# Keep the router phase's transposed activation tiles in DRAM and reload them for the projections, in place of transposing again on TensorE

A Trainium2 kernel in raw Bass, reviewed for correctness before it was run.

## The reference

~~~python
import numpy as np
import jax
import jax.numpy as jnp
def _softmax(x, axis=-1):
    return jax.nn.softmax(x, axis=axis)
def _gelu(x):
    return jax.nn.gelu(x, approximate=True)
def _silu(x):
    return jax.nn.silu(x)
def _sigmoid(x):
    return jax.nn.sigmoid(x)
def _layernorm(x, axis=-1, eps=1e-05):
    m = jnp.mean(x, axis=axis, keepdims=True)
    v = jnp.var(x, axis=axis, keepdims=True)
    return (x - m) / jnp.sqrt(v + eps)
def _scatter_add(tgt, idx, src, axis=0):
    return tgt.at[idx].add(src)
def _segment_sum(src, seg, n):
    return jax.ops.segment_sum(src, seg, n)
kernel_name = 'mk_prb_d1_jaxref_r2_31404b'
def setup_inputs(seed: int=0):
    np.random.seed(seed)
    _w = jnp.asarray
    def _L0_attn_setup():
        import jax, jax.numpy as jnp
        import numpy as np
        D_MODEL = 1024
        NHEAD = 16
        LN_EPS = 1e-05
        key = jax.random.key(seed)
        ks = jax.random.split(key, 6)
        scale = 1.0 / np.sqrt(D_MODEL)
        return {'x': jax.random.normal(ks[0], (4, 2048, D_MODEL), dtype=jnp.float32), 'Wq': jax.random.normal(ks[1], (D_MODEL, D_MODEL), dtype=jnp.float32) * scale, 'Wv': jax.random.normal(ks[2], (D_MODEL, D_MODEL), dtype=jnp.float32) * scale, 'Wg': jax.random.normal(ks[3], (D_MODEL, D_MODEL), dtype=jnp.float32) * scale, 'Wo': jax.random.normal(ks[4], (D_MODEL, D_MODEL), dtype=jnp.float32) * scale, 'beta': jnp.full((NHEAD,), -0.2, dtype=jnp.float32), 'ln_g': jnp.ones((D_MODEL,), dtype=jnp.float32), 'ln_b': jnp.zeros((D_MODEL,), dtype=jnp.float32)}
    _L0_attn_in = _L0_attn_setup()
    def _L0_ffn_setup():
        import jax, jax.numpy as jnp
        import numpy as np
        B, S, D = (1, 512, 1024)
        E, K, F = (64, 8, 384)
        C = 128
        def _moe(x, router_w, w1, v1, w2):
            T = x.shape[0]
            logits = x @ router_w.T
            probs = jax.nn.softmax(logits, axis=-1)
            wts, idx = jax.lax.top_k(probs, K)
            wts = wts / jnp.sum(wts, axis=-1, keepdims=True)
            R = T * K
            e_flat = idx.reshape(-1)
            tok = jnp.arange(R) // K
            order = jnp.argsort(e_flat)
            e_s, tok_s = (e_flat[order], tok[order])
            w_s = wts.reshape(-1)[order]
            counts = jnp.bincount(e_flat, length=E)
            starts = jnp.cumsum(counts) - counts
            pos = jnp.arange(R) - starts[e_s]
            valid = pos < C
            pos_c = jnp.minimum(pos, C - 1)
            xg = jnp.zeros((E, C, D), x.dtype).at[e_s, pos_c].add(jnp.where(valid[:, None], x[tok_s], 0.0))
            h = jax.nn.silu(jnp.einsum('ecd,efd->ecf', xg, w1)) * jnp.einsum('ecd,efd->ecf', xg, v1)
            y = jnp.einsum('ecf,efd->ecd', h, w2)
            yr = y[e_s, pos_c] * jnp.where(valid, w_s, 0.0)[:, None]
            return jnp.zeros((T, D), x.dtype).at[tok_s].add(yr)
        key = jax.random.key(seed)
        k0, k1, k2, k3, k4 = jax.random.split(key, 5)
        return {'hidden_states': jax.random.normal(k0, (B, S, D), jnp.float32), 'router_w': jax.random.normal(k1, (E, D), jnp.float32) * 0.02, 'w1': jax.random.normal(k2, (E, F, D), jnp.float32) * 0.02, 'v1': jax.random.normal(k3, (E, F, D), jnp.float32) * 0.02, 'w2': jax.random.normal(k4, (E, F, D), jnp.float32) * 0.02}
    _L0_ffn_in = _L0_ffn_setup()
    _d = {'L0_attn_x': _L0_attn_in['x'], 'L0_attn_Wq': _L0_attn_in['Wq'], 'L0_attn_Wv': _L0_attn_in['Wv'], 'L0_attn_Wg': _L0_attn_in['Wg'], 'L0_attn_Wo': _L0_attn_in['Wo'], 'L0_attn_beta': _L0_attn_in['beta'], 'L0_attn_ln_g': _L0_attn_in['ln_g'], 'L0_attn_ln_b': _L0_attn_in['ln_b'], 'L0_ffn_router_w': _L0_ffn_in['router_w'], 'L0_ffn_w1': _L0_ffn_in['w1'], 'L0_ffn_v1': _L0_ffn_in['v1'], 'L0_ffn_w2': _L0_ffn_in['w2']}
    _x0 = _d['L0_attn_x']
    _d['L0_attn_x'] = jax.random.normal(jax.random.fold_in(jax.random.key(seed), 1), (4, 1024, 1024), dtype=_x0.dtype)
    del _x0
    return _d
def reference(L0_attn_x, L0_attn_Wq, L0_attn_Wv, L0_attn_Wg, L0_attn_Wo, L0_attn_beta, L0_attn_ln_g, L0_attn_ln_b, L0_ffn_router_w, L0_ffn_w1, L0_ffn_v1, L0_ffn_w2):
    def _L0_attn_ref(x, Wq, Wv, Wg, Wo, beta, ln_g, ln_b):
        import jax, jax.numpy as jnp
        import numpy as np
        D_MODEL = 1024
        NHEAD = 16
        LN_EPS = 1e-05
        B, S, D = x.shape
        H = NHEAD
        Dh = D // H
        q = (x @ Wq).reshape(B, S, H, Dh)
        v = (x @ Wv).reshape(B, S, H, Dh)
        lam = jax.nn.sigmoid(beta)[None, :, None]
        v_t = jnp.moveaxis(v, 1, 0)
        def step(prev, vt):
            new = lam * prev + vt
            return (new, new)
        _, rest = jax.lax.scan(step, v_t[0], v_t[1:])
        states = jnp.concatenate([v_t[:1], rest], axis=0)
        states = jnp.moveaxis(states, 0, 1)
        y = (q * states).reshape(B, S, D)
        mu = jnp.mean(y, axis=-1, keepdims=True)
        var = jnp.var(y, axis=-1, keepdims=True)
        y = (y - mu) * jax.lax.rsqrt(var + LN_EPS) * ln_g + ln_b
        gate = jax.nn.silu(x @ Wg)
        y = y * gate
        return y @ Wo
    def _L0_ffn_ref(hidden_states, router_w, w1, v1, w2):
        import jax, jax.numpy as jnp
        import numpy as np
        B, S, D = (1, 512, 1024)
        E, K, F = (64, 8, 384)
        C = 128
        def _moe(x, router_w, w1, v1, w2):
            T = x.shape[0]
            logits = x @ router_w.T
            probs = jax.nn.softmax(logits, axis=-1)
            wts, idx = jax.lax.top_k(probs, K)
            wts = wts / jnp.sum(wts, axis=-1, keepdims=True)
            R = T * K
            e_flat = idx.reshape(-1)
            tok = jnp.arange(R) // K
            order = jnp.argsort(e_flat)
            e_s, tok_s = (e_flat[order], tok[order])
            w_s = wts.reshape(-1)[order]
            counts = jnp.bincount(e_flat, length=E)
            starts = jnp.cumsum(counts) - counts
            pos = jnp.arange(R) - starts[e_s]
            valid = pos < C
            pos_c = jnp.minimum(pos, C - 1)
            xg = jnp.zeros((E, C, D), x.dtype).at[e_s, pos_c].add(jnp.where(valid[:, None], x[tok_s], 0.0))
            h = jax.nn.silu(jnp.einsum('ecd,efd->ecf', xg, w1)) * jnp.einsum('ecd,efd->ecf', xg, v1)
            y = jnp.einsum('ecf,efd->ecd', h, w2)
            yr = y[e_s, pos_c] * jnp.where(valid, w_s, 0.0)[:, None]
            return jnp.zeros((T, D), x.dtype).at[tok_s].add(yr)
        b, s, d = hidden_states.shape
        x = hidden_states.transpose(1, 0, 2).reshape(s * b, d)
        out = _moe(x, router_w, w1, v1, w2)
        return out.reshape(s, b, d).transpose(1, 0, 2)
    x = L0_attn_x
    xn = _layernorm(x, axis=-1)
    x = x + _L0_attn_ref(xn, L0_attn_Wq, L0_attn_Wv, L0_attn_Wg, L0_attn_Wo, L0_attn_beta, L0_attn_ln_g, L0_attn_ln_b) + _L0_ffn_ref(xn, L0_ffn_router_w, L0_ffn_w1, L0_ffn_v1, L0_ffn_w2)
    return x
_drawn_inputs = setup_inputs
def setup_inputs(seed=0):
    import zlib
    import numpy as np
    out = dict(_drawn_inputs(seed))
    spreads = {'L0_attn_beta': (-0.20000000298023224, 0.6),
     'L0_attn_ln_g': (1.0, 0.2),
     'L0_attn_ln_b': (0.0, 0.1)}
    factors = {'L0_ffn_router_w': 3.898, 'L0_ffn_w1': 3.554, 'L0_ffn_v1': 3.427, 'L0_ffn_w2': 3.444}
    for name, (base, spread) in spreads.items():
        noise = np.random.default_rng([zlib.crc32(name.encode()), seed]).standard_normal(out[name].shape)
        drawn = base * np.exp(spread * noise) if base else spread * noise
        out[name] = jnp.asarray(drawn.astype(out[name].dtype))
    for name, factor in factors.items():
        out[name] = (out[name] * factor).astype(out[name].dtype)
    return out
~~~

## The kernel before

This version passed the check below.

Parts that the change does not touch are left out, as marked.

~~~python
from contextlib import ExitStack
import numpy as np
import concourse.bass as bass
from concourse import mybir
F32 = mybir.dt.float32
F32R = mybir.dt.float32r
I32 = mybir.dt.int32
ALU = mybir.AluOpType
ACT = mybir.ActivationFunctionType
AX_X = mybir.AxisListType.X
P = 128
TB = 512
NT = TB // P
SLOTS = 128
TOPK = 8
SEL = 64
EPB = 9
PIECES = 6
NEG = -3.0e38
EPS = 1e-5
def build(nc, x, proj_w, ew, router, lam_in, g_in, b_in, out, batches, seq, experts):
    D = x.shape[1]
    KC = D // P
    FF = ew.shape[3] * 4 // (KC * 2)
    FC = FF // P
    NTOK = batches * seq
    NB = NTOK // TB
    assert seq == 2 * TB and KC == 8 and experts == (NB - 1) * EPB + 1 and experts <= SEL
    PW = ew.shape[3]
    PK = KC // 4
    assert PW == PK * 2 * FF == FC * (D // 2)
    XW = D + SEL
    HT = 2 * TB * batches
    NPJ = 4 * KC
    RN = 1.0 / D
    ctx = ExitStack()
    with ctx:
        sem_of = {}
        def sem(name):
            sem_of[name] = ctx.enter_context(nc.semaphore(name))
            return sem_of[name]
        top = [0]
        slab_bytes = 203 * 1024
        slab = ctx.enter_context(nc.sbuf_tensor("slab", [P, slab_bytes // 4], F32))
        slab_at = nc.sbuf_base - slab_bytes
        def place(name, shape, dt, at=None):
            size = int(np.prod(shape[1:])) * 4
            if at is None:
                at = top[0]
                top[0] += size
            assert at + size <= slab_bytes, (name, at, size)
            t = nc.alloc_sbuf_tensor_at(name, shape, dt, offset=slab_at + at, align_bytes=4)
            return t
        ident = place("ident", [P, P], F32)
        ones = place("ones", [P, P], F32)
        lam = place("lam", [P, KC], F32)
        ln_g = place("ln_g", [P, KC], F32)
        ln_b = place("ln_b", [P, KC], F32)
        keep = place("keep", [P, NB], F32)
        carry = place("carry", [P, KC], F32)
        start = place("start", [P, KC], F32)
# ... lines 62 to 67 left out
        half = place("half", [P, 4], F32)
        xT_hi = place("xT_hi", [P, KC, TB], F32R)
        xT_lo = place("xT_lo", [P, KC, TB], F32R)
        at_y = top[0]
        yb = place("yb", [P, KC, TB], F32)
        z_lo = place("z_lo", [P, KC, TB], F32R, at_y)
        at_g = top[0]
        gb = place("gb", [P, KC, TB], F32)
        z_hi = place("z_hi", [P, KC, TB], F32R, at_g)
        pw_raw = place("pw_raw", [P, 2, KC, P], F32)
        pw_hi = place("pw_hi", [P, 2, KC, P], F32R)
        pw_lo = place("pw_lo", [P, 2, KC, P], F32R)
        st = place("st", [P, TB], F32)
        sq = place("sq", [P, TB], F32)
        y_sum = place("y_sum", [P, TB], F32)
        q_sum = place("q_sum", [P, TB], F32)
        tok6 = place("tok6", [P, NT, P], F32)
        tok6T = place("tok6T", [P, TB], F32R)
        ln6T = place("ln6T", [P, KC, P], F32R)
        xn = place("xn", [P, D], F32)
        ot = place("ot", [P, 2 * NT, 2 * P], F32)
        at_e = top[0]
        ew_raw = place("ew_raw", [P, 3, PW], F32)
        ew_hi = place("ew_hi", [P, 3, PW], F32R)
        ew_lo = place("ew_lo", [P, 3, PW], F32R)
        xg = place("xg", [P, XW], F32)
        gT_hi = place("gT_hi", [P, KC, P], F32R)
        gT_lo = place("gT_lo", [P, KC, P], F32R)
        sh = place("sh", [P, FF], F32)
        hh = place("hh", [P, FF], F32)
        hT_hi = place("hT_hi", [P, FC, P], F32R)
        hT_lo = place("hT_lo", [P, FC, P], F32R)
        ys = place("ys", [P, D], F32)
        end_e = top[0]
        top[0] = at_e
        xt = place("xt", [P, 8, D], F32)
        keys = place("keys", [P, HT // 2], F32)
        key_base = place("key_base", [P, HT // 2], F32)
        key_iota = place("key_iota", [P, HT // 2], I32, top[0] - HT * 4)
        r_raw = place("r_raw", [P, KC, SEL], F32)
        r_hl = place("r_hl", [P, KC, 2 * SEL], F32R)
        lg_lo = place("lg_lo", [P, 2, NT, SEL], F32)
        lg = place("lg", [P, NT, SEL], F32)
        shf = place("shf", [P, NT, SEL], F32)
        ex = place("ex", [P, NT, SEL], F32)
        rep = place("rep", [P, NT, SEL], F32)
        mk = place("mk", [P, NT, 2 * SEL], F32)
        wt = place("wt", [P, 2, NT, SEL], F32)
        m8 = place("m8", [P, NT, 8], F32)
        bn = place("bn", [P, 2, NT, 2, 6], F32)
        mv = place("mv", [P, 2, NT, 2], F32)
        ve = place("ve", [P, NT], F32)
        rs = place("rs", [P, NT], F32)
        sm = place("sm", [P, 2, NT], F32)
        nmr = place("nmr", [P, NT], F32)
        top8 = place("top8", [P, 8], F32)
        ln2 = place("ln2", [P, 2, KC], F32)
        ln2_hi = place("ln2_hi", [P, 2, KC], F32R)
        ln6 = place("ln6", [P, KC, P], F32)
        l1 = place("l1", [P, SLOTS], F32)
        l2 = place("l2", [SEL, 2 * SLOTS], F32)
        lf = place("lf", [SEL, SLOTS], F32)
        ka = place("ka", [P, SEL], I32)
        kb = place("kb", [P, SEL], I32)
        kc = place("kc", [P, SEL], I32)
        assert top[0] <= end_e, (top[0], end_e)
        psX = ctx.enter_context(nc.psum_tensor("psX", [P, 2, TB], F32))
        psH = ctx.enter_context(nc.psum_tensor("psH", [P, 2, TB], F32))
        psY = ctx.enter_context(nc.psum_tensor("psY", [P, 2, TB], F32))
        psA = ctx.enter_context(nc.psum_tensor("psA", [P, 2, TB], F32))
        chunks = lambda ps: ps[:, :, :].rearrange("p a (b c) -> p (a b) c", c=P)
        scratch = nc.dram_tensor("xn_scratch", (NTOK + P, XW), F32).ap()
        unused = nc.dram_tensor("unused", (2, P, 4), F32).ap()
        s_par = sem("s_par")
        s_const = sem("s_const")
        s_vconst = sem("s_vconst")
        s_lam = sem("s_lam")
        s_rhi, s_rlo = sem("s_rhi"), sem("s_rlo")
        s_xld = [sem(f"s_xld{u}") for u in range(8)]
        s_xst = [sem(f"s_xst{u}") for u in range(8)]
        s_wst = sem("s_wst")
        s_wtf = sem("s_wtf")
        s_spare = sem("s_spare")
        s_x0 = sem("s_x0")
        s_bn = sem("s_bn")
        s_nm = sem("s_nm")
        s_rs = sem("s_rs")
        s_xn = sem("s_xn")
        s_pT = sem("s_pT")
        s_phi, s_plo = sem("s_phi"), sem("s_plo")
        s_rt = sem("s_rt")
        s_lgl = sem("s_lgl")
        s_shf = sem("s_shf")
        s_ex = sem("s_ex")
        s_tk = sem("s_tk")
        s_wm = sem("s_wm")
        s_mT = sem("s_mT")
        s_key = sem("s_key")
        s_ext = sem("s_ext")
        s_l1 = sem("s_l1")
        s_l2 = sem("s_l2")
        s_mrg = sem("s_mrg")
# ... lines 170 to 185 left out
        s_tT = sem("s_tT")
        s_t6 = sem("s_t6")
        s_ln = sem("s_ln")
        s_lnT = sem("s_lnT")
        s_l6 = sem("s_l6")
        s_sh = sem("s_sh")
        s_t = sem("s_t")
        s_z = sem("s_z")
        s_zhi, s_zlo = sem("s_zhi"), sem("s_zlo")
        s_zlo7 = sem("s_zlo7")
        s_acc = sem("s_acc")
        s_xnl = sem("s_xnl")
        s_xT = sem("s_xT")
        s_xhi, s_xlo = sem("s_xhi"), sem("s_xlo")
        s_ew = [sem(f"s_ew{u}") for u in range(3)]
        s_ewhi, s_ewlo = sem("s_ewhi"), sem("s_ewlo")
        s_ewu = sem("s_ewu")
        s_gi = sem("s_gi")
        s_g = sem("s_g")
        s_w = sem("s_w")
        s_gT = sem("s_gT")
        s_ghi, s_glo = sem("s_ghi"), sem("s_glo")
        s_si = sem("s_si")
        s_hh = sem("s_hh")
        s_hT = sem("s_hT")
# ... lines 211 to 215 left out
        N_PAR = 4
        TKS = 7
        CS = 7
        def n1(j, mm, a):
            return NPJ * j + 4 * mm + a
        def half1(j, mm, a):
            return (NPJ // 2) * j + 2 * mm + a // 2
        def ng(j, m):
            return NPJ * j + 2 * KC + m
        def halfg(j, m):
            return (NPJ // 2) * j + KC + m // 2
        def n2(j, mm, w):
            return NPJ * j + 3 * KC + 2 * mm + w
        def half2(j, mm):
            return (NPJ // 2) * j + 3 * KC // 2 + mm
        def phases(eng, block):
            block(0, None, False)
            with eng.Fori(1, NB - 1) as j:
                block(j, EPB * (j - 1), False)
            block(NB - 1, EPB * (NB - 2), True)
        def each_vq(eng, body):
            with eng.Fori(0, KC // 2) as mm:
                body(mm)
        def each_out(eng, first, last, body, between=None):
            if first:
                with eng.Fori(0, 2) as mm:
                    body(mm, True, True, True)
                for i in range(3):
                    between(i)
                    if i < 2:
                        body(2 + i, True, True, False)
            elif last:
                with eng.Fori(0, KC // 2 - 2) as mm:
                    body(mm, True, True, False)
                body(KC // 2 - 2, False, True, False)
                body(KC // 2 - 1, False, False, False)
            else:
                with eng.Fori(0, KC // 2) as mm:
                    body(mm, True, True, False)
        def router_pairs(eng, pair):
            pair(0, True, True)
            if NB // 2 > 2:
                with eng.Fori(1, NB // 2 - 1) as pp:
                    pair(pp, False, True)
            pair(NB // 2 - 1, False, False)
        def row_of(pp, h, s):
            return (NB - 1 - h) * TB + s * P - pp * (2 * TB)
        def wait_alone(eng, semaphore, value):
            eng.wait_ge(semaphore, value)
            eng.sem_inc(s_passed, 1)
        block = ctx.enter_context(nc.Block())
        @block.sync
        def _(sp):
            sp.sem_inc(s_wtf, 2)
            def load_x(row, u):
                sp.dma_start(xt[:, u, :], x[bass.ds(row, P), :]).then_inc(s_xld[u], 16)
            for u in range(NT):
                load_x(row_of(0, 0, u), u)
            sp.dma_start(r_raw[:, :, :], router).then_inc(s_par, 16)
            sp.dma_start(lam[:, :], lam_in).then_inc(s_par, 16)
            sp.dma_start(ln_g[:, :], g_in).then_inc(s_par, 16)
            sp.dma_start(ln_b[:, :], b_in).then_inc(s_par, 16)
            for u in range(NT):
                load_x(row_of(0, 1, u), NT + u)
            def load_proj(slot, row, n_prev=None):
                if n_prev is not None:
                    sp.wait_ge(s_pwlo, n_prev)
                sp.dma_start(pw_raw[:, slot, :, :].rearrange("p k c -> p (k c)"),
                             proj_w[row, :, :]).then_inc(s_pw[slot], 16)
            def copy_x(i):
                sp.dma_start(out[bass.ds(i * P, P), :], x[bass.ds(i * P, P), :]).then_inc(s_x0, 16)
            def store_w(pp, h, first=False):
                if not first:
                    sp.wait_ge(s_wst, 16 * NT * (2 * pp + h))
                    sp.sem_inc(s_wtf, 1)
                wait_alone(sp, s_wm, 2 * pp + h + 1)
                for s in range(NT):
                    sp.dma_start(scratch[bass.ds(row_of(pp, h, s), P), D:XW],
                                 wt[:, h, s, :]).then_inc(s_wst, 16)
            def router_pair(pp, first, more):
                for h in range(2):
                    for s in range(NT):
                        u = NT * h + s
                        wait_alone(sp, s_xn, 8 * pp + u + 1)
                        sp.dma_start(scratch[bass.ds(row_of(pp, h, s), P), 0:D],
                                     xt[:, u, :]).then_inc(s_xst[u], 16)
                    if more:
                        for s in range(NT):
                            u = NT * h + s
                            sp.wait_ge(s_xst[u], 16 * (pp + 1))
                            wait_alone(sp, s_pT, 8 * pp + u + 1)
                            load_x(row_of(pp + 1, h, s), u)
                    if h == 1:
                        store_w(pp, 0, first)
                    elif not first:
                        store_w(pp - 1, 1)
                if first:
                    load_proj(0, 2, 1)
                    load_proj(1, 3, 2)
            def load_piece(e, c, n_prev=None):
                if n_prev is not None:
                    sp.wait_ge(s_ewlo, n_prev)
                sp.dma_start(ew_raw[:, c % 3, :], ew[e, c, :, :]).then_inc(s_ew[c % 3], 16)
            def load_xn(row):
                sp.dma_start(xn[:, :], scratch[bass.ds(row, P), 0:D]).then_inc(s_xnl, 16)
            def load_rest(e):
                for c in range(3):
                    load_piece(e, 3 + c, PIECES * e + 1 + c)
            def load_first(e):
                for c in range(3):
                    load_piece(e, c, PIECES * e - 2 + c)
            load_proj(0, 0)
            load_proj(1, 1)
            router_pairs(sp, router_pair)
            store_w(NB // 2 - 1, 1)
            sp.dma_start(scratch[NTOK:NTOK + P, 0:D], xt[:, 0, :]).then_inc(s_spare, 16)
            sp.dma_start(scratch[NTOK:NTOK + P, D:XW], wt[:, 0, 0, :]).then_inc(s_spare, 16)
            def run(j, e0, last):
                with_e = e0 is not None
                def vq(mm):
                    per = NTOK // P // (KC // 2)
                    for a in range(2, 6):
                        if with_e and a == 4:
                            load_rest(e0 + mm + 1)
                        load_proj(a % 2, 4 * mm + a + 2, n1(j, mm, a) + 1)
                        if not with_e:
                            for i in range((a - 2) * per // 4, (a - 1) * per // 4):
                                copy_x(per * mm + i)
                    if with_e:
                        load_first(e0 + mm + 2)
                each_vq(sp, vq)
                for m in range(2, KC + 2):
                    if with_e and m == 4:
                        load_rest(e0 + 5)
                    load_proj(m % 2, 2 * KC + m + 2, ng(j, m) + 1)
                if with_e:
                    load_first(e0 + 6)
                else:
                    sp.wait_ge(s_l1, SLOTS // 8)
                    sp.dma_start(l2[:, SLOTS:2 * SLOTS], l1[SEL:2 * SEL, :]).then_inc(s_l2, 16)
                    for u in range(8):
                        sp.wait_ge(s_xst[u], 16 * (NB // 2))
                    sp.wait_ge(s_spare, 32)
                    load_xn(TB)
                def outp(mm, loads, splits, merge):
                    if not last:
                        sp.wait_ge(s_xT, 4 * j + mm + 1)
                        load_xn((j + 1) * TB + (mm + 1) * P)
                    if with_e:
                        load_rest(e0 + 6 + mm)
                    for w in range(2, 4):
                        if loads:
                            load_proj(w % 2, 3 * KC + 2 * mm + w + 2, n2(j, mm, w) + 1)
                    if with_e and splits:
                        load_first(e0 + 7 + mm)
                def between(i):
                    if i == 0:
                        sp.wait_ge(s_ix, 5)
                        for c in range(3):
                            load_piece(0, c)
                    elif i == 1:
                        load_rest(0)
                    else:
                        load_first(1)
                each_out(sp, not with_e, last, outp, between)
            phases(sp, run)
        @block.gpsimd
        def _(pool):
            pool.sem_inc(s_sum, 1)
            pool.memset(ident[:, :], 0.0).then_inc(s_const, 1)
            pool.wait_ge(s_const, 1)
            pool.affine_select(out=ident[:, :], in_=ident[:, :], compare_op=ALU.not_equal, fill=1.0, base=0,
                               pattern=[[-1, P]], channel_multiplier=1).then_inc(s_const, 1)
            for h in range(2):
# ... lines 390 to 397 left out
            pool.dma_start(unused[1, :, :], half[:, :]).then_inc(s_acc, 16)
            with pool.Fori(0, NB) as qq:
                pool.wait_ge(s_bn, 3 * qq + 3)
                pool.tensor_tensor(rs[:, :], ve[:, :], half[:, 0:NT], ALU.pow).then_inc(s_rs, 1)
            def gather(e):
                pool.tensor_copy(g_idx[:, :], idx[:, bass.ds(e, 1)]).then_inc(s_gi, 1)
                wait_alone(pool, s_gi, e + 1)
                pool.indirect_dma_start(xg[:, :], None, scratch,
                                        bass.IndirectOffsetOnAxis(ap=g_idx[:, 0:1], axis=0)
                                        ).then_inc(s_g, 16)
            def gather_next(e):
# ... lines 409 to 411 left out
            def scatter(e, adds):
                wait_alone(pool, s_sc, 16 * (e + 1))
                wait_alone(pool, s_acc, 16 * (adds + 2))
                pool.tensor_copy(s_idx[:, :], idx[:, bass.ds(e, 1)]).then_inc(s_sci, 1)
                pool.wait_ge(s_sci, e + 1)
                wait_alone(pool, s_ys, e + 1)
                pool.indirect_dma_start(out, bass.IndirectOffsetOnAxis(ap=s_idx[:, 0:1], axis=0),
                                        ys[:, :], None, compute_op=ALU.add).then_inc(s_sc, 16)
            def add_sums(j, mm, h):
# ... lines 421 to 425 left out
            def run(j, e0, last):
# ... lines 427 to 448 left out
                if not with_e:
                    pool.wait_ge(s_x0, 16 * (NTOK // P))
                def outp(mm, loads, splits, merge):
                    if with_e:
# ... lines 453 to 456 left out
                    else:
                        wait_alone(pool, s_acc, 16 * (mm + 2))
                    wait_alone(pool, s_go, 16 * j + 8 + 2 * mm + 2 + 2)
                    pool.dma_start(out[bass.ds(j * TB, TB), bass.ds(mm * 2 * P, 2 * P)]
                                   .rearrange("(t p) c -> p t c", p=P), ot[:, bass.ds((mm % 2) * NT, NT), :],
                                   accum_op=ALU.add).then_inc(s_acc, 16)
                def between(i):
                    if i == 0:
                        pool.wait_ge(s_ix, 5)
                        pool.wait_ge(s_wst, 16 * NB * NT)
                        for u in range(8):
                            pool.wait_ge(s_xst[u], 16 * (NB // 2))
                        pool.wait_ge(s_spare, 32)
                        gather(0)
                    elif i == 2:
                        gather_next(0)
                each_out(pool, not with_e, last, outp, between)
            phases(pool, run)
            scatter(experts - 1, 4 * NB)
            pool.wait_ge(s_sc, 16 * (experts + 1))
        @block.scalar
        def _(act):
            act.sem_inc(s_go, 2)
            act.wait_ge(s_par, 16 * N_PAR)
            act.activation(lam[:, :], lam[:, :], ACT.Sigmoid).then_inc(s_lam, 1)
            act.activation(r_hl[:, :, 0:SEL], r_raw[:, :, :], ACT.Copy).then_inc(s_rhi, 1)
            def normalize(pp, h, s):
                if s == 0:
                    act.wait_ge(s_nm, 2 * pp + h + 1)
                u = NT * h + s
                act.activation(xt[:, u, :], xt[:, u, :], ACT.Identity, bias=nmr[:, s:s + 1],
                               scale=rs[:, s:s + 1]).then_inc(s_xn, 1)
            def exp_of(pp, h):
                act.wait_ge(s_shf, 2 * pp + h + 1)
                act.activation(ex[:, :, :], shf[:, :, :], ACT.Exp).then_inc(s_ex, 1)
            def logits_lo(pp, h):
                act.wait_ge(s_rt, 2 * pp + h + 1)
                act.activation(lg_lo[:, h, :, :], psA[:, h, :].rearrange("p (s e) -> p s e", e=2 * SEL)
                               [:, :, SEL:2 * SEL], ACT.Copy).then_inc(s_lgl, 1)
            def router_pair(pp, first, more):
                for h in range(2):
                    q = 2 * pp + h
                    def hi(s):
                        act.wait_ge(s_pT, NT * q + s + 1)
                        act.activation((z_hi, xT_hi)[h][:, :, s * P:(s + 1) * P], chunks((psX, psH)[s % 2]),
                                       ACT.Copy).then_inc(s_phi, 1)
                    normalize(pp, h, 0)
                    normalize(pp, h, 1)
                    if not first:
                        exp_of(pp - 1, h)
                    hi(0)
                    for s in range(2, NT):
                        normalize(pp, h, s)
                        hi(s - 1)
                    hi(NT - 1)
                    if h == 1:
                        logits_lo(pp, 0)
                    elif not first:
                        logits_lo(pp - 1, 1)
                if first:
                    for n in range(2):
                        proj_hi(n, n, 0, None)
            def proj_hi(n, slot, hf, used):
                act.wait_ge(s_pw[slot], 16 * (hf + 1))
                if used is not None:
                    act.wait_ge(s_pj, used)
                act.activation(pw_hi[:, slot, :, :], pw_raw[:, slot, :, :], ACT.Copy).then_inc(s_pwhi, 1)
            def piece_hi(e, c, used=True):
                act.wait_ge(s_ew[c % 3], 16 * (2 * e + c // 3 + 1))
                if used:
                    act.wait_ge(s_ewu, PIECES * e + c - 2)
                act.activation(ew_hi[:, c % 3, :], ew_raw[:, c % 3, :], ACT.Copy).then_inc(s_ewhi, 1)
            def silu_h(e):
                act.wait_ge(s_ewu, PIECES * e + 4)
                act.activation(sh[:, :], psH[:, 0, 0:FF], ACT.Silu).then_inc(s_si, 1)
            def hT_hi_of(e):
                act.wait_ge(s_hT, e + 1)
                act.activation(hT_hi[:, :, :].rearrange("p f c -> p (f c)"), psX[:, 0, 0:FF],
                               ACT.Copy).then_inc(s_hhi, 1)
            def y_out(e, part=None):
                if part != 1:
                    act.wait_ge(s_w, e + 1)
                    wait_alone(act, s_sc, 16 * (e + 1))
                for h in range(2) if part is None else (part,):
                    wait_alone(act, s_ewu, PIECES * e + 5 + h)
                    o = act.activation(ys[:, h * TB:(h + 1) * TB], psY[:, h, :], ACT.Copy,
                                       scale=w_tab[:, bass.ds(e, 1)])
                if part != 0:
                    o.then_inc(s_ys, 1)
            def gT_hi_of(e):
                wait_alone(act, s_g, 16 * (e + 1))
                act.activation(w_tab[:, bass.ds(e, 1)], xg[:, bass.ds(e + D, 1)], ACT.Copy).then_inc(s_w, 1)
                act.wait_ge(s_gT, e + 1)
                act.activation(gT_hi[:, :, :], chunks(psX), ACT.Copy).then_inc(s_ghi, 1)
            def hidden_part(e, c0=3):
                for c in range(c0, PIECES):
# ... lines 553 to 561 left out
            def rows6(j):
                act.wait_ge(s_tT, j + 1)
                act.activation(tok6T[:, :], psH[:, 1, :], ACT.Copy).then_inc(s_t6, 1)
            def z_hi_of(j, m):
                act.wait_ge(s_z, KC * j + m + 1)
                act.activation(z_hi[:, m, :], yb[:, m, :], ACT.Copy).then_inc(s_zhi, 1)
            def out_copy(j, mm, w):
                act.wait_ge(s_pj, n2(j, mm, w) + 1)
# ... lines 570 to 578 left out
            act.wait_ge(s_lnT, 1)
            act.activation(ln6T[:, :, :], chunks(psX), ACT.Copy).then_inc(s_l6, 1)
            exp_of(NB // 2 - 1, 1)
            def run(j, e0, last):
                with_e = e0 is not None
                def vq(mm):
                    e = None if not with_e else e0 + mm
                    S = lambda a: proj_hi(None, a % 2, half1(j, mm, a), n1(j, mm, a) - 1)
# ... lines 587 to 604 left out
                G = lambda m: proj_hi(None, m % 2, halfg(j, m), ng(j, m) - 1)
# ... lines 606 to 625 left out
                        z_hi_of(j, 0)
                    z_hi_of(j, m - 1)
                if with_e:
                    piece_hi(e + 1, 3)
                z_hi_of(j, KC - 1)
                if with_e:
                    hidden_part(e + 1, c0=4)
                def outp(mm, loads, splits, merge):
                    e = None if not with_e else e0 + 5 + mm
                    if with_e:
                        hT_hi_of(e)
                    if not last:
                        act.wait_ge(s_xT, 4 * j + mm + 1)
                        act.activation(xT_hi[:, :, bass.ds(mm * P, P)], chunks(psH), ACT.Copy).then_inc(s_xhi, 1)
                    if with_e:
                        piece_hi(e + 1, 0)
                    out_copy(j, mm, 0)
                    if with_e:
                        y_out(e, 0)
                        piece_hi(e + 1, 1)
                        y_out(e, 1)
                        gT_hi_of(e + 1)
                        piece_hi(e + 1, 2)
                    if splits:
                        proj_hi(None, 0, half2(j, mm + 1), n2(j, mm, 1) + 1)
                        proj_hi(None, 1, half2(j, mm + 1), n2(j, mm, 1) + 1)
# ... lines 652 to 656 left out
                def between(i):
# ... lines 658 to 661 left out
                    elif i == 2:
                        hidden_part(0)
                each_out(act, not with_e, last, outp, between)
            phases(act, run)
            hT_hi_of(experts - 1)
            y_out(experts - 1)
        @block.vector
        def _(dve):
            dve.sem_inc(s_vq, 2)
            dve.memset(half[:, :], -0.5).then_inc(s_vconst, 1)
            def stats_tile(pp, h, s):
                dve.wait_ge(s_xld[NT * h + s], 16 * (pp + 1))
                for i in range(2):
                    o = dve.bn_stats(bn[:, h, s, i, :], xt[:, NT * h + s, i * TB:(i + 1) * TB])
                if s == NT - 1:
                    o.then_inc(s_bn, 1)
# ... lines 678 to 699 left out
            def top8_of(pp, h):
                q = 2 * pp + h
                E = experts
# ... lines 703 to 728 left out
            def keys_of(pp):
# ... lines 730 to 732 left out
                dve.scalar_tensor_tensor(view(keys), psY[:, 0, :].unsqueeze(2), float(HT), view(key_base),
                                         ALU.mult, ALU.add).then_inc(s_key, 1)
            def router_pair(pp, first, more):
                for h in range(2):
                    nxt = h == 0 or more
# ... lines 738 to 758 left out
            def find8(src, into, n, steps, copied):
                dve.max(top8[0:src.shape[0], :], src).then_inc(steps, 1)
                dve.wait_ge(steps, 2 * n + 1)
                dve.tensor_copy(into[:, bass.ds(n * 8, 8)], top8[0:src.shape[0], :]).then_inc(copied, 1)
            def strike8(src, n, steps):
                dve.match_replace(src, top8[0:src.shape[0], :], src, -1.0).then_inc(steps, 1)
# ... lines 765 to 773 left out
            def hidden(e):
                dve.wait_ge(s_si, e + 1)
                dve.tensor_tensor(hh[:, :], psH[:, 1, 0:FF], sh[:, :], ALU.mult).then_inc(s_hh, 1)
            def hidden_part(e, c0=3):
                for c in range(c0, PIECES):
# ... lines 779 to 789 left out
            def scan(j, mm, h):
# ... lines 791 to 793 left out
                dve.tensor_tensor_scan(st[:, :], lam[:, bass.ds(m, 1)].to_broadcast([P, TB]), psA[:, 0, :],
                                       start[:, bass.ds(m, 1)], ALU.mult, ALU.add).then_inc(s_vq, 1)
            def times_q(j, mm, h):
                m = 2 * mm + h
                dve.wait_ge(s_pj, n1(j, mm, 2 * h + 1) + 1)
                dve.wait_ge(s_vq, 16 * j + 4 * mm + 2 * h + 3)
                dve.tensor_tensor(yb[:, m, :], psA[:, 1, :], st[:, :], ALU.mult).then_inc(s_vq, 1)
                dve.tensor_copy(carry[:, bass.ds(m, 1)], st[:, TB - 1:TB]).then_inc(s_car, 1)
            def shift_in(j, m):
                dve.wait_ge(s_sh, KC * j + m + 1)
# ... lines 804 to 864 left out
            def run(j, e0, last):
# ... lines 866 to 870 left out
                if not with_e:
                    dve.wait_ge(s_key, NB // 2)
                    dve.wait_ge(s_lam, 1)
                def vq(mm):
                    e = None if not with_e else e0 + mm
                    S = lambda a: proj_lo(n1(j, mm, a), a % 2)
# ... lines 877 to 901 left out
                G = lambda m: proj_lo(ng(j, m), m % 2)
# ... lines 903 to 941 left out
                    dve.wait_ge(s_l2, 16)
                    dve.wait_ge(s_lf, 1)
                def outp(mm, loads, splits, merge):
                    if with_e:
                        e = e0 + 5 + mm
                        hT_lo_of(e)
                    for r in range(8 if merge else 0):
                        find8(l2[:, :], lf, 8 * mm + r, s_mrg, s_lf)
                        strike8(l2[:, :], 8 * mm + r, s_mrg)
                    if not last:
                        dve.wait_ge(s_xhi, 4 * j + mm + 1)
                        c = bass.ds(mm * P, P)
                        dve.tensor_tensor(xT_lo[:, :, c], chunks(psH), xT_hi[:, :, c].bitcast(F32),
                                          ALU.subtract).then_inc(s_xlo, 1)
                    if with_e:
                        piece_lo(e + 1, 0)
                        piece_lo(e + 1, 1)
                        gT_lo_of(e + 1)
                        piece_lo(e + 1, 2)
                    if splits:
                        proj_lo(n2(j, mm, 2), 0)
                        proj_lo(n2(j, mm, 3), 1)
                    if with_e:
                        hidden_part(e + 1)
                def indices():
                    own = lambda i: dve.wait_ge(s_ix, i)
                    dve.wait_ge(s_lfT, 1)
                    dve.tensor_scalar(ka[:, :], psX[:, 0, 0:SEL], -1.0, float(2 * HT), ALU.mult,
                                      ALU.add).then_inc(s_ix, 1)
                    own(1)
# ... lines 972 to 979 left out
                def between(i):
# ... lines 981 to 986 left out
                    else:
                        hidden_part(0)
                each_out(dve, not with_e, last, outp, between)
            phases(dve, run)
            hT_lo_of(experts - 1)
        @block.tensor
        def _(pe):
            def three(dst, l_hi, l_lo, r_hi_, r_lo_, first, last):
                pe.matmul(dst, l_hi, r_hi_, start=first, stop=False)
                pe.matmul(dst, l_hi, r_lo_, start=False, stop=False)
                return pe.matmul(dst, l_lo, r_hi_, start=False, stop=last)
            pe.wait_ge(s_const, 2)
            def turn_tile(pp, h, s):
# ... lines 1000 to 1017 left out
            def masks_turn(pp):
# ... lines 1019 to 1021 left out
                o.then_inc(s_mT, 1)
            def router_pair(pp, first, more):
                for h in range(2):
                    prev = (pp, 0) if h == 1 else None if first else (pp - 1, 1)
# ... lines 1026 to 1133 left out
            def run(j, e0, last):
                with_e = e0 is not None
                if with_e:
                    wait_alone(pe, s_xlo, 4 * j)
                def vq(mm):
                    e = None if not with_e else e0 + mm
# ... lines 1140 to 1168 left out
                    g_proj(j, m)
                shift(j, KC - 2)
                if with_e:
                    hidden_mm(e + 1, (0,))
                shift(j, KC - 1)
                if with_e:
                    hidden_mm(e + 1, (1, 2, 3))
                def outp(mm, loads, splits, merge):
                    out_proj(j, mm, 0)
                    if with_e:
                        e = e0 + 5 + mm
                        hidden_turn(e)
                    if not last:
                        pe.wait_ge(s_xnl, 16 * (4 * j + mm + 1))
                        for k in range(KC):
                            o = pe.transpose(psH[:, k // 4, (k % 4) * P:(k % 4 + 1) * P],
                                             xn[:, k * P:(k + 1) * P], ident[:, :])
                        o.then_inc(s_xT, 1)
                    out_proj(j, mm, 1, (0,))
                    if with_e:
                        output_mm(e)
                        gather_turn(e + 1)
                    out_proj(j, mm, 1, (1,))
                    if with_e:
                        hidden_mm(e + 1)
                def between(i):
                    if i == 0:
                        pe.wait_ge(s_lf, 1 + SLOTS // 8)
                        pe.transpose(psX[:, 0, 0:SEL], lf[:, :], ident[0:SEL, 0:SEL]).then_inc(s_lfT, 1)
                    elif i == 1:
                        pe.wait_ge(s_ix, 5)
                        gather_turn(0)
                    else:
                        pe.wait_ge(s_xlo, NT)
                        hidden_mm(0)
                each_out(pe, not with_e, last, outp, between)
            phases(pe, run)
            hidden_turn(experts - 1)
            output_mm(experts - 1)
def kernel(L0_attn_x, L0_attn_Wq, L0_attn_Wv, L0_attn_Wg, L0_attn_Wo, L0_attn_beta, L0_attn_ln_g,
# ... lines 1209 to 1211 left out
    B, S, D = L0_attn_x.shape
    E, F, _ = L0_ffn_w1.shape
    K, H = D // P, L0_attn_beta.shape[0]
    NB = B * S // TB
# ... lines 1216 to 1232 left out
    aps = {n: nc.dram_tensor(n + "_dram", a.shape, F32, kind="ExternalInput").ap() for n, a in arrays.items()}
    out = nc.dram_tensor("out_dram", (B * S, D), F32, kind="ExternalOutput").ap()
# ... lines 1235 to 1239 left out
~~~

## The change

The router phase already transposes every normalised token tile on TensorE. This version also copies each transposed tile from PSUM to a two-slot buffer `xraw` and stores it in a new DRAM tensor `turned`. In the output-projection phase the next block's tiles are loaded from `turned` straight into `xn`, and ScalarE and VectorE split them into `xT_hi` and `xT_lo` from there. That removes eight TensorE transposes per tile, their use of `psH` and the semaphore `s_xT`.

~~~diff
--- before.py
+++ after.py
@@ -83,9 +83,9 @@
         q_sum = place("q_sum", [P, TB], F32)
         tok6 = place("tok6", [P, NT, P], F32)
         tok6T = place("tok6T", [P, TB], F32R)
         ln6T = place("ln6T", [P, KC, P], F32R)
-        xn = place("xn", [P, D], F32)
+        xn = place("xn", [P, KC, P], F32)
         ot = place("ot", [P, 2 * NT, 2 * P], F32)
         at_e = top[0]
         ew_raw = place("ew_raw", [P, 3, PW], F32)
         ew_hi = place("ew_hi", [P, 3, PW], F32R)
@@ -103,8 +103,9 @@
         xt = place("xt", [P, 8, D], F32)
         keys = place("keys", [P, HT // 2], F32)
         key_base = place("key_base", [P, HT // 2], F32)
         key_iota = place("key_iota", [P, HT // 2], I32, top[0] - HT * 4)
+        xraw = place("xraw", [P, 2, KC, P], F32)
         r_raw = place("r_raw", [P, KC, SEL], F32)
         r_hl = place("r_hl", [P, KC, 2 * SEL], F32R)
         lg_lo = place("lg_lo", [P, 2, NT, SEL], F32)
         lg = place("lg", [P, NT, SEL], F32)
@@ -129,15 +130,16 @@
         lf = place("lf", [SEL, SLOTS], F32)
         ka = place("ka", [P, SEL], I32)
         kb = place("kb", [P, SEL], I32)
         kc = place("kc", [P, SEL], I32)
-        assert top[0] <= end_e, (top[0], end_e)
+        assert top[0] <= slab_bytes, top[0]
         psX = ctx.enter_context(nc.psum_tensor("psX", [P, 2, TB], F32))
         psH = ctx.enter_context(nc.psum_tensor("psH", [P, 2, TB], F32))
         psY = ctx.enter_context(nc.psum_tensor("psY", [P, 2, TB], F32))
         psA = ctx.enter_context(nc.psum_tensor("psA", [P, 2, TB], F32))
         chunks = lambda ps: ps[:, :, :].rearrange("p a (b c) -> p (a b) c", c=P)
         scratch = nc.dram_tensor("xn_scratch", (NTOK + P, XW), F32).ap()
+        turned = nc.dram_tensor("xn_turned", (NTOK // P + 1, P, D), F32).ap()
         unused = nc.dram_tensor("unused", (2, P, 4), F32).ap()
         s_par = sem("s_par")
         s_const = sem("s_const")
         s_vconst = sem("s_vconst")
@@ -153,8 +155,10 @@
         s_nm = sem("s_nm")
         s_rs = sem("s_rs")
         s_xn = sem("s_xn")
         s_pT = sem("s_pT")
+        s_praw = sem("s_praw")
+        s_tst = [sem(f"s_tst{u}") for u in range(2)]
         s_phi, s_plo = sem("s_phi"), sem("s_plo")
         s_rt = sem("s_rt")
         s_lgl = sem("s_lgl")
         s_shf = sem("s_shf")
@@ -194,9 +198,8 @@
         s_zhi, s_zlo = sem("s_zhi"), sem("s_zlo")
         s_zlo7 = sem("s_zlo7")
         s_acc = sem("s_acc")
         s_xnl = sem("s_xnl")
-        s_xT = sem("s_xT")
         s_xhi, s_xlo = sem("s_xhi"), sem("s_xlo")
         s_ew = [sem(f"s_ew{u}") for u in range(3)]
         s_ewhi, s_ewlo = sem("s_ewhi"), sem("s_ewlo")
         s_ewu = sem("s_ewu")
@@ -259,8 +262,10 @@
                     pair(pp, False, True)
             pair(NB // 2 - 1, False, False)
         def row_of(pp, h, s):
             return (NB - 1 - h) * TB + s * P - pp * (2 * TB)
+        def row_tile(pp, h, s):
+            return (NB - 1 - h) * NT + s - pp * (2 * NT)
         def wait_alone(eng, semaphore, value):
             eng.wait_ge(semaphore, value)
             eng.sem_inc(s_passed, 1)
         block = ctx.enter_context(nc.Block())
@@ -291,15 +296,22 @@
                 wait_alone(sp, s_wm, 2 * pp + h + 1)
                 for s in range(NT):
                     sp.dma_start(scratch[bass.ds(row_of(pp, h, s), P), D:XW],
                                  wt[:, h, s, :]).then_inc(s_wst, 16)
+            def save(pp, h, s):
+                wait_alone(sp, s_praw, 8 * pp + NT * h + s + 1)
+                sp.dma_start(turned[bass.ds(row_tile(pp, h, s), 1), :, :].rearrange("a p c -> p (a c)"),
+                             xraw[:, s % 2, :, :].rearrange("p k c -> p (k c)")).then_inc(s_tst[s % 2], 16)
             def router_pair(pp, first, more):
                 for h in range(2):
                     for s in range(NT):
                         u = NT * h + s
                         wait_alone(sp, s_xn, 8 * pp + u + 1)
                         sp.dma_start(scratch[bass.ds(row_of(pp, h, s), P), 0:D],
                                      xt[:, u, :]).then_inc(s_xst[u], 16)
+                        if s > 0:
+                            save(pp, h, s - 1)
+                    save(pp, h, NT - 1)
                     if more:
                         for s in range(NT):
                             u = NT * h + s
                             sp.wait_ge(s_xst[u], 16 * (pp + 1))
@@ -315,10 +327,11 @@
             def load_piece(e, c, n_prev=None):
                 if n_prev is not None:
                     sp.wait_ge(s_ewlo, n_prev)
                 sp.dma_start(ew_raw[:, c % 3, :], ew[e, c, :, :]).then_inc(s_ew[c % 3], 16)
-            def load_xn(row):
-                sp.dma_start(xn[:, :], scratch[bass.ds(row, P), 0:D]).then_inc(s_xnl, 16)
+            def load_xn(tile):
+                sp.dma_start(xn[:, :, :].rearrange("p k c -> p (k c)"),
+                             turned[bass.ds(tile, 1), :, :].rearrange("a p c -> p (a c)")).then_inc(s_xnl, 16)
             def load_rest(e):
                 for c in range(3):
                     load_piece(e, 3 + c, PIECES * e + 1 + c)
             def load_first(e):
@@ -327,8 +340,9 @@
             load_proj(0, 0)
             load_proj(1, 1)
             router_pairs(sp, router_pair)
             store_w(NB // 2 - 1, 1)
+            sp.dma_start(turned[NTOK // P, :, :], xt[:, 1, :]).then_inc(s_spare, 16)
             sp.dma_start(scratch[NTOK:NTOK + P, 0:D], xt[:, 0, :]).then_inc(s_spare, 16)
             sp.dma_start(scratch[NTOK:NTOK + P, D:XW], wt[:, 0, 0, :]).then_inc(s_spare, 16)
             def run(j, e0, last):
                 with_e = e0 is not None
@@ -354,14 +368,16 @@
                     sp.wait_ge(s_l1, SLOTS // 8)
                     sp.dma_start(l2[:, SLOTS:2 * SLOTS], l1[SEL:2 * SEL, :]).then_inc(s_l2, 16)
                     for u in range(8):
                         sp.wait_ge(s_xst[u], 16 * (NB // 2))
-                    sp.wait_ge(s_spare, 32)
-                    load_xn(TB)
+                    sp.wait_ge(s_spare, 48)
+                    for u in range(2):
+                        sp.wait_ge(s_tst[u], 16 * (NTOK // P // 2))
+                    load_xn(NT)
                 def outp(mm, loads, splits, merge):
                     if not last:
-                        sp.wait_ge(s_xT, 4 * j + mm + 1)
-                        load_xn((j + 1) * TB + (mm + 1) * P)
+                        sp.wait_ge(s_xlo, 4 * j + mm + 1)
+                        load_xn((j + 1) * NT + mm + 1)
                     if with_e:
                         load_rest(e0 + 6 + mm)
                     for w in range(2, 4):
                         if loads:
@@ -465,9 +481,9 @@
                         pool.wait_ge(s_ix, 5)
                         pool.wait_ge(s_wst, 16 * NB * NT)
                         for u in range(8):
                             pool.wait_ge(s_xst[u], 16 * (NB // 2))
-                        pool.wait_ge(s_spare, 32)
+                        pool.wait_ge(s_spare, 48)
                         gather(0)
                     elif i == 2:
                         gather_next(0)
                 each_out(pool, not with_e, last, outp, between)
@@ -497,8 +513,11 @@
                 for h in range(2):
                     q = 2 * pp + h
                     def hi(s):
                         act.wait_ge(s_pT, NT * q + s + 1)
+                        if not first or h == 1 or s >= 2:
+                            wait_alone(act, s_tst[s % 2], 16 * (2 * q + s // 2))
+                        act.activation(xraw[:, s % 2, :, :], chunks((psX, psH)[s % 2]), ACT.Copy).then_inc(s_praw, 1)
                         act.activation((z_hi, xT_hi)[h][:, :, s * P:(s + 1) * P], chunks((psX, psH)[s % 2]),
                                        ACT.Copy).then_inc(s_phi, 1)
                     normalize(pp, h, 0)
                     normalize(pp, h, 1)
@@ -634,10 +653,10 @@
                     e = None if not with_e else e0 + 5 + mm
                     if with_e:
                         hT_hi_of(e)
                     if not last:
-                        act.wait_ge(s_xT, 4 * j + mm + 1)
-                        act.activation(xT_hi[:, :, bass.ds(mm * P, P)], chunks(psH), ACT.Copy).then_inc(s_xhi, 1)
+                        act.wait_ge(s_xnl, 16 * (4 * j + mm + 1))
+                        act.activation(xT_hi[:, :, bass.ds(mm * P, P)], xn[:, :, :], ACT.Copy).then_inc(s_xhi, 1)
                     if with_e:
                         piece_hi(e + 1, 0)
                     out_copy(j, mm, 0)
                     if with_e:
@@ -950,9 +969,9 @@
                         strike8(l2[:, :], 8 * mm + r, s_mrg)
                     if not last:
                         dve.wait_ge(s_xhi, 4 * j + mm + 1)
                         c = bass.ds(mm * P, P)
-                        dve.tensor_tensor(xT_lo[:, :, c], chunks(psH), xT_hi[:, :, c].bitcast(F32),
+                        dve.tensor_tensor(xT_lo[:, :, c], xn[:, :, :], xT_hi[:, :, c].bitcast(F32),
                                           ALU.subtract).then_inc(s_xlo, 1)
                     if with_e:
                         piece_lo(e + 1, 0)
                         piece_lo(e + 1, 1)
@@ -1177,14 +1196,8 @@
                     out_proj(j, mm, 0)
                     if with_e:
                         e = e0 + 5 + mm
                         hidden_turn(e)
-                    if not last:
-                        pe.wait_ge(s_xnl, 16 * (4 * j + mm + 1))
-                        for k in range(KC):
-                            o = pe.transpose(psH[:, k // 4, (k % 4) * P:(k % 4 + 1) * P],
-                                             xn[:, k * P:(k + 1) * P], ident[:, :])
-                        o.then_inc(s_xT, 1)
                     out_proj(j, mm, 1, (0,))
                     if with_e:
                         output_mm(e)
                         gather_turn(e + 1)
~~~

## The check

The check is the build for the chip, then a run in the instruction-level simulator with its race detector on. The run must end, and the outputs must be finite and agree with the reference within bounds. The ways it can end:

A. it passes
B. a data race: two accesses to the same memory (SBUF, PSUM or DRAM) that nothing orders, a PSUM bank conflict among them
C. a semaphore race: a wait that different increments can meet, or an increment or clear that is not ordered with a wait and can change what the wait sees
D. deadlock or hang: instructions wait on each other for ever, whether the build finds the cycle, the simulator stops, or the run times out
E. NaN or inf turns up in an output or on the way
F. wrong values: finite, but they differ from the reference by more than the check allows
G. a read of memory that was never written or still holds another tile's data, or an access out of bounds
H. the build refuses the kernel: no space, an operand or instruction that the hardware rules do not allow, or a check of the builder such as low-precision accumulation
I. the chip stops the program with an error

## The review, before the run

**Router order, the riskiest part.** SP now waits on ScalarE (`wait_alone(sp, s_praw, ...)`), and ScalarE waits on SP's stores (`wait_alone(act, s_tst[s % 2], 16 * (2 * q + s // 2))`).
- Within a block, ScalarE runs n0, n1, hi0, n2, hi1, n3, hi2, hi3. SP runs store0, store1, save0, store2, save1, store3, save2, save3. hi2 needs save0 and hi3 needs save1; both are issued in time.
- Across blocks, SP ends block q with `store_w` of q-1, which waits on `s_wm`. The exponent for q-1 runs on ScalarE in block q+1, after two normalizes and before hi0.
- hi0 and hi1 of block q+1 need only saves from block q. hi2 needs save0 of block q+1, which SP issues after that `store_w`.
- So VectorE must finish the weights of q-1 before its third `xT_lo`/`z_lo` subtraction in block q+1. Otherwise there is a cycle that the old code did not have.
- That VectorE code is not shown. `exp_of` sits before hi0, so the shifted logits must already be done by then. `top8_of` is long enough to hold the weights too, and would then finish before the first subtraction.

**Counts.**
- `s_tst[u]`: slot use n is 2q + s//2, and 16n is waited for. Only pp=0, h=0, s<2 skips the wait. There are 32 saves, 16 per slot, and the final wait is 16*16 = 256. One store per slot is in flight, so no partial count can satisfy a wait.
- `s_praw`: 8pp + 4h + s + 1 matches the ScalarE order.
- `s_spare`: three DMAs, and both waits are now 48.
- `s_xnl`: one load in flight; each next load follows `s_xlo`.

**`xn`.** The load is followed by ScalarE (`s_xnl`), then VectorE (`s_xhi`), then SP (`s_xlo`), then the next load. VectorE's read is ordered through ScalarE. SP's `s_xlo` wait precedes its `s_ewlo` waits, and VectorE does the two in the same order, so there is no cycle.

**`xT_hi` reuse.** ScalarE no longer waits for TensorE directly here. Its `z_hi_of(j, KC - 1)` follows the gate product, which needs the last gate projection. The old reads are therefore finished.

**PSUM.** The extra copy of `psX`/`psH` precedes the copy that increments `s_phi`. VectorE follows through `s_phi`, and TensorE through `s_plo` or, for the first two tiles of a block, through `s_xn`, so no two engines meet in a bank. In the output phase `psH` only loses users.

**Space.**
- The expert tiles take 78080 bytes and the router tiles now take 81456, hence the relaxed assert.
- The base is about 120.6 KB, so the top is near 202 KB of 207872 bytes.
- Nothing is placed past the router tail.

**Aliases after the 8 KiB shift.**
- `xraw` lies under `ew_lo` and `xg`. The gather waits on `s_ix` 5. That follows VectorE's `s_xhi` wait, ScalarE's `s_xnl` wait, and SP's `s_tst` waits before `load_xn(NT)`.
- `ew_lo` follows the same chain.
- `wt` now lies under `hT_hi` and `hT_lo`, which are written after a gather that waited on `s_wst` and `s_spare`.
- `ys` now covers `top8` and `ln6`; both are dead well before block 1.

**Indices and layout.**
- `row_tile` equals `row_of` divided by 128.
- The highest load is tile 7*4+4 = 32, the spare tile, which is written from `xt[:, 1, :]`.
- `xraw[p, k, c]` and `xn[p, k, c]` agree.
- `"a p c -> p (a c)"` groups a size-1 dimension that is not adjacent to `c`. It needs a builder that ignores the stride of size-1 dimensions.

**Numerics.** The saved values are fp32 copies of the same transposes, with the same hi/lo split. VectorE's two SBUF inputs both start at partition 0, so they share a quadrant, as the Trainium skill's "VectorE: DVE Perf Modes" asks.

**Least trust:** SP's `store_w` wait standing ahead of the next block's `save`, with only two `xraw` slots.

A 69%, B 8%, C 2%, D 10%, E 1%, F 2%, G 2%, H 5%, I 1%

Forecast: A.

## The result

The version passed the check. It also gave the right result on a Trainium2 chip.

## Which parts matter

Each of these was run through the same check:

- the change without its part at lines 302 to 331 (from `if more:`) of the kernel before: deadlocked ("DeadlockException: Deadlock detected! / simulate(): machine quiescent with 47 timeline(s) still parked — deadlock: /   core 0 I-1364: parked on SemWait { wait: SyncWait { sync_type: semaphore, id: 126, ant_name: Some("s_bn"), wait_mode: sem_ge_reg, wait_value: None, wait_reg: Some("Pool_tmp_1361") }, receive_overhead_ns: 35 }")

## Why

The change adds a coupling in the router phase: ScalarE cannot reuse an `xraw` slot until SP has stored it, and SP cannot store a slot until ScalarE has filled it.

**The slot handshake.** In a block, ScalarE runs normalize 0 and 1, `hi(0)`, normalize 2, `hi(1)`, normalize 3, `hi(2)`, `hi(3)`. SP runs store 0, store 1, save 0, store 2, save 1, store 3, save 2, save 3.
- `wait_alone(act, s_tst[s % 2], 16 * (2 * q + s // 2))` asks for 2q saves at s = 0, 1 and 2q + 1 at s = 2, 3. Each slot gets two saves per block, so the wait names exactly the save before this copy.
- One more in that count would ask for a save that itself waits for this copy.
- Each save waits on `s_praw` for the copy just made, and that copy waited for the slot's previous store, so at most one store per slot is in flight.

**The run with a part left out.** The removed part contains the calls to `save`, the new `load_xn` and the spare store to `turned`.
- In ScalarE's program the first `s_tst` wait is in `hi(2)` of block 0: 16 × (0 + 1) = 16 on `s_tst[0]`. In SP's program the save that should meet it comes after store 1 of that block. Without the calls nothing increments `s_tst`, so ScalarE stays there.
- The message names a Pool wait on `s_bn`, one of 47 parked timelines. VectorE raises `s_bn`, so by this reading it is a consequence. The text does not name the first wait to stop.

**The cross-block order.** At the end of block q, SP waits in `store_w` for the weights of block q-1. Their exponent runs on ScalarE in block q+1, ahead of `hi(0)`.
- `hi(0)` and `hi(1)` of block q+1 need only saves from block q, which SP issues before that wait. `hi(2)` needs a save that SP issues after it.
- VectorE must therefore finish those weights without the third tile of block q+1. Its code there is left out; the pass shows that no cycle closes.
- Moving `exp_of` behind `hi(2)` would close one, if the weights behind `s_wm` wait for that exponent, as a softmax needs; the lines that raise `s_wm` are left out (not run).

**The DRAM round trip.** Before `load_xn(NT)`, SP waits on both `s_tst` semaphores for 16 × 16 = 256, and 32 tiles make 16 saves per slot. The last prefetch reads tile 7 × 4 + 4 = 32, one past the data. Nothing consumes it, but the spare store gives it written bytes and `s_spare` 48 orders it. Dropping only that store, with the waits left at 48, would leave SP and Pool waiting (not run).

**`xn`.** ScalarE reads after `s_xnl`, VectorE after `s_xhi`, and SP reloads after `s_xlo`. A reload gated on `s_xhi` would have raced VectorE's subtraction (not run).

**`xT_hi`.** The transposes used to put this write behind TensorE's earlier work. What orders it now passes through left-out lines. The visible `G` waits for `ng(j, m) - 1`. If it is called up to m = 9, as SP loads, that is 32j + 24, which includes the last gate projection. The race detector found no unordered access.

**Space.** Router tiles take 81456 bytes against 78080 for expert tiles. The new assert checks the whole slab, and no placement follows. `xraw` lies under `ew_lo` and `xg`, which are first written after the `s_tst` waits through `s_xnl`, `s_xhi` and `s_ix`.

**Numerics.** `turned` holds fp32 copies of the router's transposes, and the hi/lo split is unchanged.

The evidence does not settle whether each single wait is needed, how much slack VectorE leaves, or whether the change is faster.

## On a chip

This version also gave the right result on a Trainium2 chip, so correctness there is observed for that result; other DMA timings and any speed gain are not shown. The store and reload through `turned` rests on full-count semaphore waits, which the Trainium skill's "DMA: Bandwidth & Descriptors" requires because sharing a queue does not order one DMA's read after another's write.

## The review in hindsight

The forecast was right. The deciding step was the trip-by-trip order of ScalarE's `hi` against SP's saves: "hi2 needs save0 and hi3 needs save1; both are issued in time", followed by the finding that `hi(0)` and `hi(1)` of the next block need only saves from the block before. The counts of 256 per slot and 48 for `s_spare` hold, and so do the aliases it names after the 8 KiB shift.

The place named as least trusted lies in the coupling that the run with a part left out touches: without the saves the kernel deadlocks. That run removes the saves altogether, so it does not test the subtler cycle through `store_w`.

One step is weaker than it reads. "`top8_of` is long enough to hold the weights too" infers an order on VectorE from the length of left-out lines. The review did say that this code is not shown and kept 10% for a deadlock, so the doubt was priced.

The `xT_hi` argument through `z_hi_of` also rests on left-out code. The visible `G` helper, with its wait for `ng(j, m) - 1`, would have been a second route to check. The doubt about `"a p c -> p (a c)"` was closed by the run: the build accepted it and the values agreed with the reference.

## What to carry to other kernels

When a change makes a compute engine wait for a store that another queue issues, write both programs in order and check that every wait of the issuing queue ahead of that store can be met without the waiting engine passing its new wait. The run without the saves shows what a store wait that is never met looks like, though not a cycle of order: a deadlock whose quoted message names a different engine and a different semaphore. When data goes to DRAM and comes back, wait before a load for the full count of every store whose bytes it reads, since the DMA page says a shared queue does not order them.
